# A change to a kernel

A Trainium2 kernel in raw Bass. Each change is traced through the code before it is run; then its result is given, and at the end why.

## The inputs

From the reference program:

~~~python
kernel_name = 'mk_perceiver_d1_seqx_r2_e246e9'
~~~

The reference program's inputs, by name, type and shape:

~~~text
x: float32 [8, 64, 512]
ctx_1024: float32 [8, 1601, 512]
L0_xattn_Wq: float32 [512, 512]
L0_xattn_bq: float32 [512]
L0_xattn_Wk: float32 [512, 512]
L0_xattn_bk: float32 [512]
L0_xattn_Wv: float32 [512, 512]
L0_xattn_bv: float32 [512]
L0_xattn_Wo: float32 [512, 512]
L0_xattn_bo: float32 [512]
L0_attn_Wk: float32 [512, 64]
L0_attn_Wv: float32 [512, 64]
L0_attn_Wq: float32 [8, 512, 64]
L0_attn_Wp: float32 [512, 512]
L0_attn_bp: float32 [512]
L0_ffn_rW: float32 [512, 8]
L0_ffn_rb: float32 [8]
L0_ffn_W1: float32 [8, 512, 2048]
L0_ffn_b1: float32 [8, 2048]
L0_ffn_W2: float32 [8, 2048, 512]
L0_ffn_b2: float32 [8, 512]
L0_ffn_sW1: float32 [2, 512, 2048]
L0_ffn_sb1: float32 [2, 2048]
L0_ffn_sW2: float32 [2, 2048, 512]
L0_ffn_sb2: float32 [2, 512]
~~~

## The kernel

This version passes the check below. Parts that the changes do not touch are left out, as marked.

~~~python
from contextlib import ExitStack
import concourse.bass as bass
from concourse import mybir
F32 = mybir.dt.float32
F32R = mybir.dt.float32r
U32 = mybir.dt.uint32
I32 = mybir.dt.int32
ALU = mybir.AluOpType
ACT = mybir.ActivationFunctionType
AX = mybir.AxisListType
P = 128
D = 512
NB = 8
NQ = 64
SKV = 1601
PARTS = [(0, 384), (384, 384), (768, 384), (1152, 449)]
WID = 450
EPS = 1e-5
XSCALE = float(32) ** -0.5
ASCALE = float(512) ** -0.5
NE = 8
HID = 2048
class Engine:
    def __init__(self, name, sem):
        self.name, self.sem, self.n, self.ops, self.seen = name, sem, 0, [], {}
    def wait(self, *marks):
        for m in marks:
            if m is None:
                continue
            sem, value = m
            if self.seen.get(id(sem), 0) >= value:
                continue
            self.seen[id(sem)] = value
            self.ops.append(lambda e, sem=sem, value=value: e.wait_ge(sem, value))
    def do(self, fn):
        self.ops.append(fn)
    def mark(self, fn):
        self.n += 1
        sem = self.sem
        self.ops.append(lambda e: fn(e).then_inc(sem, 1))
        return (sem, self.n)
    def emit(self, e):
        for op in self.ops:
            op(e)
class Landing:
    def __init__(self, sem):
        self.sem, self.n = sem, 0
    def load(self, q, dst, src):
        self.n += 16
        sem = self.sem
        q.do(lambda e: e.dma_start(dst, src).then_inc(sem, 16))
        return (sem, self.n)
def build(nc, x, ctx0, ctx1, ctx2, ctx3, wq, bq, wk, bk, wv, bv, wo, bo, ak, av, aq, ap_, abp, rw, rb,
# ... lines 54 to 56 left out
    with st:
        def sb(name, shape, dt=F32):
            return st.enter_context(nc.sbuf_tensor(name, shape, dt))
        def sem(name):
            return st.enter_context(nc.semaphore(name))
        PE, DVE, AC, PL, SP = (Engine(n, sem("done_" + n)) for n in ("pe", "dve", "act", "pool", "sp"))
        def landing(name):
            return Landing(sem("load_" + name))
        bank = [st.enter_context(nc.psum_tensor(f"bank{i}", [P, 512], F32)) for i in range(8)]
        sc2 = None
        NR = 5
        ident = sb("ident", [P, P])
        mask = sb("mask", [P, 64])
        iota8 = sb("iota8", [P, 8])
        iota8i = sb("iota8i", [P, 8], I32)
        epsb = sb("epsb", [P, 1])
        xres = sb("xres", [P, 4, D])
        xn = sb("xn", [P, 4, D])
        xT = sb("xT", [P, 4, D])
# ... lines 76 to 85 left out
        rbt = sb("rbt", [P, 8])
        rwt = sb("rwt", [P, 4, 8])
        b1t = sb("b1t", [P, 10, 16])
        b2t = sb("b2t", [10, D])
        akt = sb("akt", [P, 4, 64])
        avt = sb("avt", [P, 4, 128])
        part1 = ExitStack()
        def sb1(name, shape, dt=F32):
            return part1.enter_context(nc.sbuf_tensor(name, shape, dt))
# ... lines 95 to 103 left out
        wqt = sb1("wqt", [P, 4, D])
        wot = sb1("wot", [P, 4, D])
# ... lines 106 to 124 left out
        c_sm = landing("small")
        m_sm = None
        def load_ctx(i):
            b, s = divmod(i, 4)
            n = PARTS[s][1]
            ctx_loaded[i] = c_ctx[i % 2].load(SP, ctxt[:, i % 2, 0:4 * n], ctxs[s][b])
# ... lines 131 to 133 left out
        for dst, src in ((bqt, bq), (bkt, bk), (bvt, bv), (bot, bo), (bpt, abp), (rbt, rb), (rwt, rw),
                         (b1t, b1), (b2t, b2), (akt, ak), (avt, av)):
            m_sm = c_sm.load(SP, dst[:], src)
        c_wo = landing("wo")
        m_wo = c_wo.load(SP, wot[:], wo)
        c_aw = landing("aw")
        z = PL.mark(lambda e: e.memset(ident[:], 0.0))
        PL.wait(z)
        z = m_id = PL.mark(lambda e: e.affine_select(out=ident[:], in_=ident[:], compare_op=ALU.not_equal, fill=1.0,
                                                 base=0, pattern=[[-1, P]], channel_multiplier=1))
        PL.wait(z)
        z = PL.mark(lambda e: e.memset(mask[:], 0.0))
        PL.wait(z)
        z = PL.mark(lambda e: e.affine_select(out=mask[0:64, :], in_=mask[0:64, :], compare_op=ALU.is_ge, fill=-1e30,
                                          base=0, pattern=[[-1, 64]], channel_multiplier=1))
        PL.wait(z)
        m_mask = PL.mark(lambda e: e.affine_select(out=mask[64:128, :], in_=mask[64:128, :], compare_op=ALU.is_ge,
                                                   fill=-1e30, base=0, pattern=[[-1, 64]], channel_multiplier=1))
        PL.wait(m_mask)
        m_io = PL.mark(lambda e: e.iota(iota8i[:], pattern=[[1, 8]], base=0, channel_multiplier=0))
        PL.wait(m_io)
        m_q0 = PL.mark(lambda e: e.memset(qblk[:], 0.0))
        PL.wait(m_q0)
        PL.wait(m_q0)
        z = PL.mark(lambda e: e.memset(sel[:], 0.0))
        for h in range(4):
            PL.wait(z)
            z = m_sel = PL.mark(lambda e, h=h: e.memset(sel[:, h, 32 * h:32 * h + 32], 1.0))
        for t_ in (cxh, cxl):
            for u in range(2):
                m_pad = DVE.mark(lambda e, t_=t_, u=u: e.memset(t_[:, u, :, 449:450].bitcast(F32), 0.0))
        m_eps = DVE.mark(lambda e: e.memset(epsb[:], EPS))
        DVE.wait(m_io)
        m_iota = DVE.mark(lambda e: e.tensor_copy(iota8[:], iota8i[:]))
        def layernorm(src, srcs_ready, ident_ready, banks, bank_free):
            for t in range(4):
                DVE.wait(srcs_ready[t])
                m = DVE.mark(lambda e, t=t: e.bn_stats(stats[:, t, :], src[:, t, :]))
            DVE.wait(m)
            for t in range(4):
                m = DVE.mark(lambda e, t=t: e.bn_aggr(mv[:, t, :], stats[:, t, :]))
            AC.wait(m, m_eps)
            m = AC.mark(lambda e: e.activation(sd[:], mv[:, :, 1], ACT.Sqrt, bias=epsb[:, 0:1]))
            DVE.wait(m)
            m = DVE.mark(lambda e: e.reciprocal(rstd[:], sd[:]))
            DVE.wait(m)
            ms = []
            for t in range(4):
                ms.append(DVE.mark(lambda e, t=t: e.tensor_scalar(xn[:, t, :], src[:, t, :], mv[:, t, 0:1],
                                                                  rstd[:, t:t + 1], ALU.subtract, ALU.mult)))
            PE.wait(ident_ready)
            done = []
            for c in range(4):
                PE.wait(bank_free[c])
                for t in range(4):
                    PE.wait(ms[t])
                    f = lambda e, c=c, t=t: e.transpose(banks[c][:, t * P:(t + 1) * P],
                                                        xn[:, t, c * P:(c + 1) * P], ident[:])
                    if t == 3:
                        m = PE.mark(f)
                    else:
                        PE.do(f)
                E = (AC, DVE)[c % 2]
                E.wait(m)
                if E is AC:
                    done.append(E.mark(lambda e, c=c: e.copy(xT[:, c, :], banks[c][:])))
                else:
                    done.append(E.mark(lambda e, c=c: e.tensor_copy(xT[:, c, :], banks[c][:])))
            return done, ms
# ... lines 203 to 222 left out
        DVE.wait(m_sm)
        for t in range(4):
            m_xr = DVE.mark(lambda e, t=t: e.tensor_tensor(xres[:, t, :], xres[:, t, :], bot[:], ALU.add))
        def split(hi, lo, src, ready, E_lo):
            AC.wait(*ready)
            mh = AC.mark(lambda e: e.copy(hi, src))
            E_lo.wait(*ready, mh)
            ml_ = E_lo.mark(lambda e: e.tensor_tensor(lo, src, hi.bitcast(F32), ALU.subtract))
            return mh, ml_
# ... lines 232 to 236 left out
        def split_ctx(i):
            s, u = i % 4, i % 2
            n = PARTS[s][1]
            src = ctxt[:, u, 0:4 * n].rearrange("p (c k) -> p c k", c=4)
            mh, ml_ = split(cxh[:, u, :, 0:n], cxl[:, u, :, 0:n], src,
                            [ctx_loaded[i], cx_free[u], m_pad], PL)
            cx_ready[i] = (mh, ml_)
            if i + 2 < 4 * NB:
                SP.wait(ml_)
                load_ctx(i + 2)
# ... lines 247 to 261 left out
        def take_pj():
            i = pj_n[0] % 2
            pj_n[0] += 1
            return i
# ... lines 266 to 307 left out
        PER = len(chunks) // NB
# ... lines 309 to 375 left out
        def batch_out(b, m):
            y = b % 2
            md = dacc_m[0]
            for hb, E in ((0, DVE), (1, AC)):
                E.wait(m, cU_free[y])
                src = po[hb][:, :].rearrange("p (g h q) -> p g h q", g=2, h=4)
                for h in range(4):
                    r = slice(32 * h, 32 * h + 32)
                    cp = (lambda e, o, i_: e.copy(o, i_)) if E is AC else (lambda e, o, i_: e.tensor_copy(o, i_))
                    f = lambda e, cp=cp, r=r, h=h, src=src, hb=hb: cp(e, cU[r, y, 2 * hb:2 * hb + 2, :],
                                                                      src[r, :, h, :])
                    mm = E.mark(f)
                po_free[hb] = mm
            def tail():
                j = take_pj()
                PE.wait(pj_free[j], md, m_sel)
                dv = dacc[:, y, :].rearrange("p (g h q) -> p g h q", g=4, h=4)
                for h in range(4):
                    f = lambda e, h=h: e.matmul(pj[j][:, 0:256], sel[:, h, :], dv[:, :, h, :],
                                                start=(h == 0), stop=(h == 3))
                    m = PE.mark(f) if h == 3 else PE.do(f)
                dacc_free[y] = m
                DVE.wait(m, cT_free[0] if y == 0 else None)
                pj_free[j] = m = DVE.mark(lambda e: e.reciprocal(rden, pj[j][:, 0:256]))
                DVE.wait(m, *po_free_of)
                m = DVE.mark(lambda e: e.tensor_tensor(cU[:, y, :, :], cU[:, y, :, :],
                                                       rden.rearrange("p (g q) -> p g q", g=4), ALU.mult))
                DVE.wait(m, m_sm)
                m = DVE.mark(lambda e: e.tensor_tensor(cT[:, :, 64 * y:64 * y + 64], cU[:, y, :, :], bvt[:],
                                                       ALU.add))
                cU_free[y] = m
                return m
            def tail2(m):
                if b % 2:
                    t = b // 2
                    i2 = take_pj()
                    PE.wait(pj_free[i2], m, m_wo)
                    for kk in range(4):
                        f = lambda e, kk=kk: e.matmul(pj[i2][:], cT[:, kk, :], wot[:, kk, :],
                                                      start=(kk == 0), stop=(kk == 3))
                        mo = PE.mark(f) if kk == 3 else PE.do(f)
                    cT_free[0] = mo
                    DVE.wait(mo, m_xr)
                    x2_ready[t] = pj_free[i2] = DVE.mark(lambda e: e.tensor_tensor(
                        xres[:, t, :], pj[i2][:], xres[:, t, :], ALU.add))
            po_free_of = list(po_free)
            tail = (tail, tail2)
            return tail
# ... lines 424 to 459 left out
        p1_end = x2_ready[3]
        ln2, _ = layernorm(xres, x2_ready, m_id, bank[2:6], [sc_free[0][0], sc_free[0][1], sc_free[1][0], sc_free[1][1]])
        ring = sb("ring", [P, NR, 2048])
        part2 = ExitStack()
        def sb2(name, shape, dt=F32):
            return part2.enter_context(nc.sbuf_tensor(name, shape, dt))
# ... lines 466 to 472 left out
        oT = sb2("oT", [P, 2048])[:]
        SP.wait(p1_end)
        c_aw.load(SP, aqt[:], aq)
        m_aw = c_aw.load(SP, apt[:], ap_)
        mx = sb2("mx", [P, 32])
        rs = sb2("rs", [P, 32])
        PE.wait(m_aw, m_sm)
        last_pe = m
        PE.wait(pj_free[0])
# ... lines 482 to 488 left out
        bfree = {2: ln2[0], 3: ln2[1], 4: ln2[2], 5: ln2[3], 6: po_free[0], 7: po_free[1]}
        mq2 = [None] * 8
        for h in range(8):
# ... lines 492 to 497 left out
            E = (AC, DVE)[h % 2]
# ... lines 499 to 571 left out
        bfree[0], bfree[1] = mk2, mv2
        mo_ = []
        for b in range(8):
# ... lines 575 to 579 left out
            E = (DVE, AC)[b % 2]
# ... lines 581 to 591 left out
        x3_ready = []
# ... lines 593 to 606 left out
        ln3, _ = layernorm(xres, x3_ready, m_id, bank[0:4], [bfree[i] for i in range(4)])
        part2.close()
        gates = sb("gates", [P, 4, 8])
        top = sb("top", [P, 4, 8])
        tidx = sb("tidx", [P, 4, 8], U32)
        tif = sb("tif", [P, 4, 8])
        pr = sb("pr", [P, 4, 4])
        wts = sb("wts", [P, 4, 10])
        wtm = sb("wtm", [P, 4, 8])
        wT = sb("wT", [10, 512])[:]
        PE.wait(bfree[4])
        for t in range(4):
            for c in range(4):
                PE.wait(ln3[c])
                f = lambda e, t=t, c=c: e.matmul(bank[4][:, 8 * t:8 * t + 8], xT[:, c, 128 * t:128 * t + 128],
                                                 rwt[:, c, :], start=(c == 0), stop=(c == 3))
                m = PE.mark(f) if c == 3 else PE.do(f)
        DVE.wait(m)
        m = DVE.mark(lambda e: e.tensor_tensor(gates[:], bank[4][:, 0:32].rearrange("p (t e) -> p t e", t=4),
                                               rbt[:].unsqueeze(1).to_broadcast([P, 4, 8]), ALU.add))
        bfree[4] = m
        DVE.wait(m)
        for t in range(4):
            m = DVE.mark(lambda e, t=t: e.max(top[:, t, :], gates[:, t, :]))
        DVE.wait(m)
        for t in range(4):
            m = DVE.mark(lambda e, t=t: e.max_index(tidx[:, t, :], top[:, t, :], gates[:, t, :]))
        DVE.wait(m)
        DVE.do(lambda e: e.tensor_copy(tif[:], tidx[:]))
        m = DVE.mark(lambda e: e.tensor_tensor(pr[:, :, 0], top[:, :, 1], top[:, :, 0], ALU.subtract))
        AC.wait(m)
        m = AC.mark(lambda e: e.activation(pr[:, :, 1], pr[:, :, 0], ACT.Exp))
        DVE.wait(m)
        m = DVE.mark(lambda e: e.tensor_scalar(pr[:, :, 2], pr[:, :, 1], 1.0, None, ALU.add))
        DVE.wait(m)
        m = DVE.mark(lambda e: e.reciprocal(pr[:, :, 2], pr[:, :, 2]))
        DVE.wait(m)
        m = DVE.mark(lambda e: e.tensor_tensor(pr[:, :, 3], pr[:, :, 2], pr[:, :, 1], ALU.mult))
        m0 = DVE.mark(lambda e: e.memset(wts[:], 0.5))
        DVE.wait(m, m0)
        for t in range(4):
            DVE.mark(lambda e, t=t: e.tensor_scalar(wts[:, t, 0:8], iota8[:], tif[:, t, 0:1], pr[:, t, 2:3],
                                                    ALU.is_equal, ALU.mult))
            m = DVE.mark(lambda e, t=t: e.tensor_scalar(wtm[:, t, :], iota8[:], tif[:, t, 1:2], pr[:, t, 3:4],
                                                        ALU.is_equal, ALU.mult))
        DVE.wait(m)
        m_w = DVE.mark(lambda e: e.tensor_tensor(wts[:, :, 0:8], wts[:, :, 0:8], wtm[:], ALU.add))
        PE.wait(m_w, bfree[5])
        for t in range(4):
            f = lambda e, t=t: e.transpose(bank[5][0:10, 128 * t:128 * t + 128], wts[:, t, :], ident[:])
            m = PE.mark(f) if t == 3 else PE.do(f)
        AC.wait(m)
        m_wT = bfree[5] = AC.mark(lambda e: e.copy(wT, bank[5][0:10, :]))
        hT = sb("hT", [P, 16, 512])
        ring_land = [landing(f"ring{i}") for i in range(NR)]
        ring_free = [None] * NR
        units = [(e, kind, q) for e in range(10) for q in range(4) for kind in (0, 1)]
        loaded = {}
        def load_unit(n):
            e, kind, q = units[n]
            s = n % NR
            SP.wait(ring_free[s])
            src = (w1, w2)[kind][e, q]
            loaded[units[n]] = (s, ring_land[s].load(SP, ring[:, s, :], src))
        for n in range(NR):
            load_unit(n)
        nload = [NR]
        def unit_done(m):
            n = nload[0]
            s = n % NR
            ring_free[s] = m
            if n < len(units):
                load_unit(n)
            nload[0] += 1
        hfree = [ln3[0], ln3[1], ln3[2], ln3[3]]
        yfree = [bfree[4], bfree[5], bfree[6], bfree[7]]
        for t in range(4):
            PE.wait(yfree[t], m_wT)
            m = PE.mark(lambda e, t=t: e.matmul(bank[4 + t][:], wT[:, 128 * t:128 * t + 128], b2t[:],
                                                start=True, stop=True))
            DVE.wait(m)
            yfree[t] = acc_m = DVE.mark(lambda e, t=t: e.tensor_tensor(xres[:, t, :], bank[4 + t][:], xres[:, t, :],
                                                                       ALU.add))
        h_done = {}
        hT_free = {}
        AC.wait(m_aw)
        def hid(e_, j):
            q, jj = divmod(j, 4)
            s, ml = loaded[e_, 0, q]
            b_ = j % 4
            PE.wait(hfree[b_], ml)
            wv_ = ring[:, s, :].rearrange("p (c h) -> p c h", c=4)
            for c in range(4):
                f = lambda e, c=c: e.matmul(bank[b_][:], wv_[:, c, 128 * jj:128 * jj + 128], xT[:, c, :],
                                            start=(c == 0), stop=(c == 3))
                m = PE.mark(f) if c == 3 else PE.do(f)
            if jj == 3:
                unit_done(m)
            AC.wait(m, hT_free.get(j))
            h_done[e_, j] = hfree[b_] = AC.mark(lambda e: e.activation(hT[:, j, :], bank[b_][:], ACT.Gelu,
                                                                      bias=b1t[:, e_, j:j + 1]))
        def down(e_, j):
            q, jj = divmod(j, 4)
            s, ml = loaded[e_, 1, q]
            PE.wait(ml, h_done[e_, j])
            wv_ = ring[:, s, :].rearrange("p (c h) -> p c h", c=4)
            for t in range(4):
                if j == 0:
                    PE.wait(yfree[t])
                f = lambda e, t=t: e.matmul(bank[4 + t][:], hT[:, j, 128 * t:128 * t + 128], wv_[:, jj, :],
                                            start=(j == 0), stop=(j == 15))
                m = PE.mark(f) if (t == 3 or j == 15) else PE.do(f)
                if j == 15:
                    DVE.wait(m, acc_m)
                    yfree[t] = DVE.mark(lambda e, t=t: e.scalar_tensor_tensor(
                        xres[:, t, :], bank[4 + t][:], wts[:, t, e_:e_ + 1], xres[:, t, :], ALU.mult, ALU.add))
            hT_free[j] = m
            if jj == 3:
                unit_done(m)
        order = [(e_, j) for e_ in range(10) for j in range(16)]
        LAG = 3
        for n in range(len(order) + LAG):
            if n < len(order):
                hid(*order[n])
            if n >= LAG:
                if n - LAG > 0 and order[n - LAG][1] == 0:
                    for t in range(4):
                        DVE.wait(yfree[t])
                down(*order[n - LAG])
        c_out = landing("out")
        for t in range(4):
            SP.wait(yfree[t])
            mo = c_out.load(SP, out[t], xres[:, t, :])
        SP.wait(mo)
        block = st.enter_context(nc.Block())
        block.tensor(PE.emit)
# ... lines 743 to 746 left out
def kernel(**inputs):
# ... lines 748 to 752 left out
    def rows(w):
        return c(w.reshape(4, P, -1).transpose(1, 0, 2))
    def spread(v):
        return c(np.broadcast_to(v.reshape(1, -1), (P, v.size)))
    ctxT = a["ctx_1024"].transpose(0, 2, 1).reshape(NB, 4, P, SKV).transpose(0, 2, 1, 3)
    arrays = {"x": c(a["x"].reshape(4, P, D).transpose(1, 0, 2))}
# ... lines 759 to 775 left out
    w1 = np.concatenate([a["L0_ffn_W1"], a["L0_ffn_sW1"]])
    arrays["w1"] = c(w1.reshape(10, 4, P, 4, 512).transpose(0, 3, 2, 1, 4)).reshape(10, 4, P, 2048)
    b1 = np.concatenate([a["L0_ffn_b1"], a["L0_ffn_sb1"]])
    arrays["b1"] = c(b1.reshape(10, 16, P).transpose(2, 0, 1))
    w2 = np.concatenate([a["L0_ffn_W2"], a["L0_ffn_sW2"]])
# ... lines 781 to 783 left out
    args = {k: nc.dram_tensor("in_" + k, v.shape, mybir.dt.from_np(v.dtype), kind="ExternalInput").ap()
            for k, v in arrays.items()}
    o = nc.dram_tensor("out_0", (4, P, D), F32, kind="ExternalOutput").ap()
# ... lines 787 to 790 left out
~~~

## The check

Each version is built for the chip and then run in the instruction-level simulator with its race detector on. The run must end, and the outputs must be finite and agree with the reference within bounds. A version can fail by a data race, a semaphore race, a deadlock, NaN or inf, wrong values, a read of memory that it has not written, or a refusal by the build. The simulator fills memory that was never written with NaN and refuses most reads of bytes that still belong to an earlier tile.

## Change 1, to the kernel above

~~~diff
--- before.py
+++ after.py
@@ -3,6 +3,7 @@
 from concourse import mybir
 F32 = mybir.dt.float32
 F32R = mybir.dt.float32r
+BF16 = mybir.dt.bfloat16
 U32 = mybir.dt.uint32
 I32 = mybir.dt.int32
 ALU = mybir.AluOpType
@@ -39,9 +40,19 @@
         sem = self.sem
         self.ops.append(lambda e: fn(e).then_inc(sem, 1))
         return (sem, self.n)
-    def emit(self, e):
-        for op in self.ops:
-            op(e)
+    def when(self, cond):
+        self.outer = self.ops
+        self.ops = []
+        self.outer.append((cond, self.ops))
+    def always(self):
+        self.ops = self.outer
+    def emit(self, e, ops=None):
+        for op in self.ops if ops is None else ops:
+            if isinstance(op, tuple):
+                with e.If(op[0]()):
+                    self.emit(e, op[1])
+            else:
+                op(e)
 class Landing:
     def __init__(self, sem):
         self.sem, self.n = sem, 0
@@ -64,11 +75,11 @@
             return Landing(sem("load_" + name))
         bank = [st.enter_context(nc.psum_tensor(f"bank{i}", [P, 512], F32)) for i in range(8)]
         sc2 = None
-        NR = 5
+        NR = 9
         ident = sb("ident", [P, P])
         mask = sb("mask", [P, 64])
         iota8 = sb("iota8", [P, 8])
-        iota8i = sb("iota8i", [P, 8], I32)
+        iotai = sb("iotai", [P, 256], I32)
         epsb = sb("epsb", [P, 1])
         xres = sb("xres", [P, 4, D])
         xn = sb("xn", [P, 4, D])
@@ -85,7 +96,11 @@
         bpt = sb("bpt", [P, D])
         rbt = sb("rbt", [P, 8])
         rwt = sb("rwt", [P, 4, 8])
-        b1t = sb("b1t", [P, 10, 16])
+        b1s = sb("b1s", [P, 2, 16])
+        iota128 = sb("iota128", [P, P])
+        kio = sb("kio", [P, 15, 8])
+        tri = sb("tri", [P, P], BF16)
+        ones = sb("ones", [P, P], BF16)
         b2t = sb("b2t", [10, D])
         akt = sb("akt", [P, 4, 64])
         avt = sb("avt", [P, 4, 128])
@@ -102,7 +117,7 @@
         kT = sb1("kT", [P, 2, 4, WID])
         vv = sb1("vv", [P, 2, 4, D])
         wqt = sb1("wqt", [P, 4, D])
-        wot = sb1("wot", [P, 4, D])
+        wot = wqt
         qblk = sb1("qblk", [P, 4, NB, 256])
         tt = sb1("tt", [P, 2, 1024])
         ss = sb1("ss", [P, 2, 1024])
@@ -132,10 +147,9 @@
         m_wv = c_wv.load(SP, wvt[:], wv)
         load_ctx(1)
         for dst, src in ((bqt, bq), (bkt, bk), (bvt, bv), (bot, bo), (bpt, abp), (rbt, rb), (rwt, rw),
-                         (b1t, b1), (b2t, b2), (akt, ak), (avt, av)):
-            m_sm = c_sm.load(SP, dst[:], src)
+                         (b1s[:, 0, :], b1[8]), (b1s[:, 1, :], b1[9]), (b2t, b2), (akt, ak), (avt, av)):
+            m_sm = c_sm.load(SP, dst[:] if hasattr(dst, "name") else dst, src)
         c_wo = landing("wo")
-        m_wo = c_wo.load(SP, wot[:], wo)
         c_aw = landing("aw")
         z = PL.mark(lambda e: e.memset(ident[:], 0.0))
         PL.wait(z)
@@ -150,7 +164,16 @@
         m_mask = PL.mark(lambda e: e.affine_select(out=mask[64:128, :], in_=mask[64:128, :], compare_op=ALU.is_ge,
                                                    fill=-1e30, base=0, pattern=[[-1, 64]], channel_multiplier=1))
         PL.wait(m_mask)
-        m_io = PL.mark(lambda e: e.iota(iota8i[:], pattern=[[1, 8]], base=0, channel_multiplier=0))
+        z = PL.mark(lambda e: e.memset(ones[:], 1.0))
+        PL.wait(z)
+        z = PL.mark(lambda e: e.memset(tri[:], 1.0))
+        PL.wait(z)
+        z = PL.mark(lambda e: e.affine_select(out=tri[:], in_=tri[:], compare_op=ALU.is_ge, fill=0.0,
+                                              base=-1, pattern=[[1, P]], channel_multiplier=-1))
+        PL.wait(z)
+        z = PL.mark(lambda e: e.iota(iotai[:, 0:P], pattern=[[1, P]], base=0, channel_multiplier=0))
+        PL.wait(z)
+        m_io = PL.mark(lambda e: e.iota(iotai[:, P:P + 120], pattern=[[1, 15], [0, 8]], base=0, channel_multiplier=0))
         PL.wait(m_io)
         m_q0 = PL.mark(lambda e: e.memset(qblk[:], 0.0))
         PL.wait(m_q0)
@@ -164,7 +187,9 @@
                 m_pad = DVE.mark(lambda e, t_=t_, u=u: e.memset(t_[:, u, :, 449:450].bitcast(F32), 0.0))
         m_eps = DVE.mark(lambda e: e.memset(epsb[:], EPS))
         DVE.wait(m_io)
-        m_iota = DVE.mark(lambda e: e.tensor_copy(iota8[:], iota8i[:]))
+        DVE.do(lambda e: e.tensor_copy(iota8[:], iotai[:, 0:8]))
+        DVE.do(lambda e: e.tensor_copy(iota128[:], iotai[:, 0:P]))
+        m_iota = DVE.mark(lambda e: e.tensor_copy(kio[:], iotai[:, P:P + 120].rearrange("p (k e) -> p k e", e=8)))
         def layernorm(src, srcs_ready, ident_ready, banks, bank_free):
             for t in range(4):
                 DVE.wait(srcs_ready[t])
@@ -220,6 +245,8 @@
                     qblk[r, g, :, 64 * h:64 * h + 64], bk_[r, :].rearrange("p (b q) -> p b q", b=NB),
                     ACT.Identity, bias=bqs[r, g:g + 1], scale=XSCALE))
             q_done.append(mq)
+        SP.wait(m)
+        m_wo = c_wo.load(SP, wot[:], wo)
         DVE.wait(m_sm)
         for t in range(4):
             m_xr = DVE.mark(lambda e, t=t: e.tensor_tensor(xres[:, t, :], xres[:, t, :], bot[:], ALU.add))
@@ -457,9 +484,29 @@
         tail = batch_out(NB - 1, m)
         tail[1](tail[0]())
         part1.close()
+        NBLK = 15
+        regs = {}
         p1_end = x2_ready[3]
         ln2, _ = layernorm(xres, x2_ready, m_id, bank[2:6], [sc_free[0][0], sc_free[0][1], sc_free[1][0], sc_free[1][1]])
         ring = sb("ring", [P, NR, 2048])
+        ring_land = [landing(f"ring{i}") for i in range(NR)]
+        ring_free = {}
+        units = [("s", e, q, kind) for e in (8, 9) for q in range(4) for kind in (0, 1)]
+        units += [("r", k, q, kind) for k in range(NBLK) for kind in (0, 1) for q in range(4)]
+        number = {u: n for n, u in enumerate(units)}
+        loaded = {}
+        def load_unit(u):
+            n = number[u]
+            what, k, q, kind = u
+            SP.wait(ring_free[units[n - NR]] if n >= NR else p1_end)
+            src = (w1, w2)[kind]
+            land = ring_land[n % NR]
+            if what == "s":
+                loaded[u] = land.load(SP, ring[:, n % NR, :], src[k, q])
+            else:
+                land.n += 16
+                SP.do(lambda e: e.dma_start(ring[:, n % NR, :], src[regs["e", k], q]).then_inc(land.sem, 16))
+                loaded[u] = (land.sem, land.n)
         part2 = ExitStack()
         def sb2(name, shape, dt=F32):
             return part2.enter_context(nc.sbuf_tensor(name, shape, dt))
@@ -474,6 +521,8 @@
         SP.wait(p1_end)
         c_aw.load(SP, aqt[:], aq)
         m_aw = c_aw.load(SP, apt[:], ap_)
+        for u in units[:NR]:
+            load_unit(u)
         mx = sb2("mx", [P, 32])
         rs = sb2("rs", [P, 32])
         PE.wait(m_aw, m_sm)
@@ -604,138 +653,363 @@
             m = DVE.mark(lambda e, t=t, bi=bi: e.tensor_tensor(xres[:, t, :], bank[bi][:], xres[:, t, :], ALU.add))
             bfree[bi] = m
             x3_ready.append(m)
+        p2_end = x3_ready[3]
         ln3, _ = layernorm(xres, x3_ready, m_id, bank[0:4], [bfree[i] for i in range(4)])
         part2.close()
+        wT = sb("wT", [10, 512])
+        G = sb("G", [P, 2, 4, P])
+        GA = xT[:, 0, :].rearrange("p (t k) -> p t k", t=4)
+        GB = xT[:, 1, :].rearrange("p (t k) -> p t k", t=4)
+        GwT = xT[:, 2:4, :].rearrange("p a (t k) -> p a t k", t=4)
+        xg = sb("xg", [P, 2, 4, P])
+        b1r = sb("b1r", [P, NBLK, 16])
         gates = sb("gates", [P, 4, 8])
         top = sb("top", [P, 4, 8])
         tidx = sb("tidx", [P, 4, 8], U32)
         tif = sb("tif", [P, 4, 8])
         pr = sb("pr", [P, 4, 4])
         wts = sb("wts", [P, 4, 10])
-        wtm = sb("wtm", [P, 4, 8])
-        wT = sb("wT", [10, 512])[:]
-        PE.wait(bfree[4])
+        oh = sb("oh", [P, 2, 4, 8])
+        ohw = sb("ohw", [P, 2, 4, 8])
+        sel8 = sb("sel8", [P, 4, 8], BF16)
+        cnt = sb("cnt", [P, 8])
+        nbk = sb("nbk", [P, 2, 8])
+        ends = sb("ends", [P, 3, 8])
+        base = sb("base", [P, 8])
+        gsl = sb("gsl", [P, 4, 8])
+        gse = sb("gse", [P, 2, 4, 8])
+        gs = sb("gs", [P, 2, 4])
+        gsk = sb("gsk", [P, 2, 2, 4])
+        kcmp = sb("kcmp", [P, 15, 8])
+        kexp = sb("kexp", [P, 16])
+        kint = sb("kint", [P, 16], I32)
+        part3 = ExitStack()
+        def sb3(name, shape, dt=F32):
+            return part3.enter_context(nc.sbuf_tensor(name, shape, dt))
+        xTh = sb3("xTh", [P, 4, D], F32R)
+        xTl = sb3("xTl", [P, 4, D], F32R)
+        wsh = sb3("wsh", [P, 3, 2048], F32R)
+        wsl = sb3("wsl", [P, 3, 2048], F32R)
+        hr = sb3("hr", [P, 2, D])
+        hh = sb3("hh", [P, 4, D], F32R)
+        hl = sb3("hl", [P, 4, D], F32R)
+        ws_ready, ws_free = {}, {}
+        def split_unit(n):
+            if n >= 16:
+                return
+            u = units[n]
+            x_ = n % 3
+            ready = [loaded[u], p2_end] + ([ws_free[n - 3]] if n >= 3 else [])
+            mh, ml_ = split(wsh[:, x_, :], wsl[:, x_, :], ring[:, n % NR, :], ready, DVE)
+            ws_ready[n] = (mh, ml_)
+            ring_free[u] = ml_
+            if units[n + NR][0] == "s":
+                load_unit(units[n + NR])
+        x_split = []
+        for c in range(4):
+            AC.wait(ln3[c])
+            mh = AC.mark(lambda e, c=c: e.copy(xTh[:, c, :], xT[:, c, :]))
+            DVE.wait(mh, ln3[c])
+            x_split += [mh, DVE.mark(lambda e, c=c: e.tensor_tensor(xTl[:, c, :], xT[:, c, :],
+                                                                    xTh[:, c, :].bitcast(F32), ALU.subtract))]
         for t in range(4):
             for c in range(4):
                 PE.wait(ln3[c])
-                f = lambda e, t=t, c=c: e.matmul(bank[4][:, 8 * t:8 * t + 8], xT[:, c, 128 * t:128 * t + 128],
+                f = lambda e, t=t, c=c: e.matmul(bank[2][:, 8 * t:8 * t + 8], xT[:, c, 128 * t:128 * t + 128],
                                                  rwt[:, c, :], start=(c == 0), stop=(c == 3))
                 m = PE.mark(f) if c == 3 else PE.do(f)
-        DVE.wait(m)
-        m = DVE.mark(lambda e: e.tensor_tensor(gates[:], bank[4][:, 0:32].rearrange("p (t e) -> p t e", t=4),
-                                               rbt[:].unsqueeze(1).to_broadcast([P, 4, 8]), ALU.add))
-        bfree[4] = m
-        DVE.wait(m)
+        m_gates = m
+        split_unit(0)
+        split_unit(1)
+        def dve(fn, *waits):
+            DVE.wait(chain[0], *waits)
+            chain[0] = DVE.mark(fn)
+            return chain[0]
+        chain = [None]
+        def route1():
+            b_free2 = dve(lambda e: e.tensor_tensor(gates[:], bank[2][:, 0:32].rearrange("p (t e) -> p t e", t=4),
+                                                    rbt[:].unsqueeze(1).to_broadcast([P, 4, 8]), ALU.add), m_gates)
+            for t in range(4):
+                dve(lambda e, t=t: e.max(top[:, t, :], gates[:, t, :]))
+            for t in range(4):
+                dve(lambda e, t=t: e.max_index(tidx[:, t, :], top[:, t, :], gates[:, t, :]))
+            m = dve(lambda e: e.tensor_tensor(pr[:, :, 0], top[:, :, 1], top[:, :, 0], ALU.subtract))
+            AC.wait(m)
+            me = AC.mark(lambda e: e.activation(pr[:, :, 1], pr[:, :, 0], ACT.Exp))
+            dve(lambda e: e.tensor_copy(tif[:], tidx[:]))
+            for n_ in range(2):
+                dve(lambda e, n_=n_: e.tensor_tensor(oh[:, n_, :, :], iota8[:].unsqueeze(1).to_broadcast([P, 4, 8]),
+                                                     tif[:, :, n_:n_ + 1].to_broadcast([P, 4, 8]), ALU.is_equal))
+            m_sel8 = dve(lambda e: e.tensor_tensor(sel8[:], oh[:, 0, :, :], oh[:, 1, :, :], ALU.add))
+            dve(lambda e: e.tensor_scalar(pr[:, :, 2], pr[:, :, 1], 1.0, None, ALU.add), me)
+            dve(lambda e: e.reciprocal(pr[:, :, 2], pr[:, :, 2]))
+            dve(lambda e: e.tensor_tensor(pr[:, :, 3], pr[:, :, 2], pr[:, :, 1], ALU.mult))
+            for n_ in range(2):
+                dve(lambda e, n_=n_: e.tensor_tensor(ohw[:, n_, :, :], oh[:, n_, :, :],
+                                                     pr[:, :, 2 + n_:3 + n_].to_broadcast([P, 4, 8]), ALU.mult))
+            dve(lambda e: e.memset(wts[:], 0.5))
+            m_w = dve(lambda e: e.tensor_tensor(wts[:, :, 0:8], ohw[:, 0, :, :], ohw[:, 1, :, :], ALU.add))
+            PE.wait(m_sel8, b_free2, m_io)
+            for t in range(4):
+                for t_ in range(t + 1):
+                    f = lambda e, t=t, t_=t_: e.matmul(bank[2][:, 8 * t:8 * t + 8], (tri if t_ == t else ones)[:],
+                                                       sel8[:, t_, :], start=(t_ == 0), stop=(t_ == t))
+                    PE.do(f)
+            for t_ in range(4):
+                f = lambda e, t_=t_: e.matmul(bank[2][:, 32:40], ones[:], sel8[:, t_, :], start=(t_ == 0),
+                                              stop=(t_ == 3))
+                m_pos = PE.mark(f) if t_ == 3 else PE.do(f)
+            return m_pos, m_w
+        def route2(m_pos, m_w):
+            PE.wait(m_w, ln3[3])
+            for t in range(4):
+                f = lambda e, t=t: e.transpose(bank[3][0:10, 128 * t:128 * t + 128], wts[:, t, :], ident[:])
+                m = PE.mark(f) if t == 3 else PE.do(f)
+            AC.wait(m)
+            m_wT = AC.mark(lambda e: e.copy(wT[:], bank[3][0:10, :]))
+            dve(lambda e: e.tensor_copy(cnt[:], bank[2][:, 32:40]), m_pos)
+            dve(lambda e: e.tensor_scalar(nbk[:, 0, :], cnt[:], 0.0, None, ALU.is_gt))
+            for n_ in range(3):
+                dve(lambda e, n_=n_: e.scalar_tensor_tensor(nbk[:, (n_ + 1) % 2, :], cnt[:], 128.0 * (n_ + 1),
+                                                            nbk[:, n_ % 2, :], ALU.is_gt, ALU.add))
+            src = nbk[:, 1, :]
+            for n_, d in enumerate((1, 2, 4)):
+                dve(lambda e, n_=n_, d=d, src=src: e.tensor_copy(ends[:, n_, 0:d], src[:, 0:d]))
+                dve(lambda e, n_=n_, d=d, src=src: e.tensor_tensor(ends[:, n_, d:8], src[:, d:8], src[:, 0:8 - d],
+                                                                   ALU.add))
+                src = ends[:, n_, :]
+            end = ends[:, 2, :]
+            dve(lambda e: e.tensor_tensor(kcmp[:], kio[:], end.unsqueeze(1).to_broadcast([P, 15, 8]), ALU.is_ge))
+            dve(lambda e: e.tensor_reduce(kexp[:, 0:15], kcmp[:], AX.X, ALU.add))
+            dve(lambda e: e.tensor_scalar(kexp[:, 0:15], kexp[:, 0:15], 7.0, None, ALU.min))
+            dve(lambda e: e.tensor_copy(kexp[:, 15:16], end[:, 7:8]))
+            m_int = dve(lambda e: e.tensor_copy(kint[:], kexp[:]))
+            dve(lambda e: e.tensor_tensor(base[:], end, nbk[:, 1, :], ALU.subtract))
+            m_b2 = dve(lambda e: e.scalar_tensor_tensor(gsl[:], base[:].unsqueeze(1).to_broadcast([P, 4, 8]), 128.0,
+                                                        bank[2][:, 0:32].rearrange("p (t e) -> p t e", t=4),
+                                                        ALU.mult, ALU.add))
+            dve(lambda e: e.tensor_tensor(gse[:], oh[:], gsl[:].unsqueeze(1).to_broadcast([P, 2, 4, 8]), ALU.mult))
+            dve(lambda e: e.tensor_reduce(gs[:], gse[:], AX.X, ALU.add))
+            for E in (SP, PE, AC, DVE):
+                E.wait(m_int)
+                E.do(lambda e, E=E: regs.__setitem__(("n", E.name), e.value_load(kint[0:1, 15:16], min_val=0,
+                                                                               max_val=NBLK)))
+            return m_wT, m_b2
+        bank3_free = [None]
+        G_free = [None, None]
+        xg_ready, gwt_ready = {}, {}
+        xg_free, gwt_free = [None, None], [None, None]
+        g_marks = {}
+        def build_G(k):
+            y = k % 2
+            dve(lambda e: e.tensor_scalar(gsk[:, y, :, :], gs[:], -128.0 * k, None, ALU.add))
+            io = iota128[:].unsqueeze(1).to_broadcast([P, 4, P])
+            for n_, X in ((0, GA), (1, GB)):
+                dve(lambda e, n_=n_, X=X: e.tensor_tensor(X, io, gsk[:, y, n_, :].unsqueeze(2).to_broadcast(
+                    [P, 4, P]), ALU.is_equal), gw_used[0])
+            mg = dve(lambda e: e.tensor_tensor(G[:, y, :, :], GA, GB, ALU.add), G_free[y])
+            for n_, X in ((0, GA), (1, GB)):
+                dve(lambda e, n_=n_, X=X: e.tensor_tensor(X, X, pr[:, :, 2 + n_:3 + n_].to_broadcast(
+                    [P, 4, P]), ALU.mult))
+            mw = dve(lambda e: e.tensor_tensor(GA, GA, GB, ALU.add))
+            g_marks[k] = (mg, mw)
+        gw_used = [m_gates]
+        def gather(k):
+            y = k % 2
+            mg, mw = g_marks[k]
+            PE.wait(mg, bank3_free[0])
+            for c in range(4):
+                for t in range(4):
+                    f = lambda e, c=c, t=t: e.matmul(bank[3][:, P * c:P * c + P], xn[:, t, P * c:P * c + P],
+                                                     G[:, y, t, :], start=(t == 0), stop=(t == 3))
+                    m = PE.mark(f) if (c == 3 and t == 3) else PE.do(f)
+            G_free[y] = m
+            DVE.wait(m, xg_free[y])
+            xg_ready[k] = bank3_free[0] = DVE.mark(lambda e: e.tensor_copy(
+                xg[:, y, :, :], bank[3][:].rearrange("p (c k) -> p c k", c=4)))
+        def turn(k):
+            y = k % 2
+            PE.wait(g_marks[k][1], bank3_free[0])
+            for t in range(4):
+                f = lambda e, t=t: e.transpose(bank[3][:, P * t:P * t + P], GA[:, t, :], ident[:])
+                m = PE.mark(f) if t == 3 else PE.do(f)
+            gw_used[0] = m
+            AC.wait(m, gwt_free[y])
+            gwt_ready[k] = bank3_free[0] = AC.mark(lambda e: e.copy(
+                GwT[:, y, :, :], bank[3][:].rearrange("p (c k) -> p c k", c=4)))
+        def load_block(k):
+            if k >= NE:
+                SP.when(lambda k=k: regs["n", "sp"] > k)
+            SP.do(lambda e: regs.__setitem__(("e", k), e.value_load(kint[0:1, k:k + 1], min_val=0, max_val=7)))
+            m = b1_land[k]
+            SP.do(lambda e: e.dma_start(b1r[:, k, :], b1[regs["e", k]]).then_inc(m.sem, 16))
+            for kind in (0, 1):
+                for q in range(4):
+                    load_unit(("r", k, q, kind))
+            if k >= NE:
+                SP.always()
+        b1_land = [landing(f"b1_{k}") for k in range(NBLK)]
+        hfree = [ln3[0], ln3[1]]
+        h_done, hb_free = {}, {}
+        order = [(e_, j) for e_ in range(2) for j in range(16)]
+        def hid(n):
+            e_, j = order[n]
+            q, jj = divmod(j, 4)
+            un = number["s", 8 + e_, q, 0]
+            b_, r_ = n % 2, n % 4
+            PE.wait(hfree[b_], *ws_ready[un], *x_split)
+            k_ = 0
+            for c in range(4):
+                for w_, x_ in ((wsh, xTh), (wsh, xTl), (wsl, xTh)):
+                    f = lambda e, c=c, w_=w_, x_=x_, k_=k_: e.matmul(
+                        bank[b_][:], w_[:, un % 3, 512 * c + 128 * jj:512 * c + 128 * jj + 128], x_[:, c, :],
+                        start=(k_ == 0), stop=(k_ == 11))
+                    m = PE.mark(f) if k_ == 11 else PE.do(f)
+                    k_ += 1
+            if jj == 3:
+                ws_free[un] = m
+            AC.wait(m, h_done.get(n - 2))
+            hfree[b_] = mg = AC.mark(lambda e: e.activation(hr[:, n % 2, :], bank[b_][:], ACT.Gelu,
+                                                            bias=b1s[:, e_, j:j + 1]))
+            DVE.wait(mg, hb_free.get(n - 4))
+            mh = DVE.mark(lambda e: e.tensor_copy(hh[:, r_, :], hr[:, n % 2, :]))
+            DVE.wait(mh)
+            h_done[n] = DVE.mark(lambda e: e.tensor_tensor(hl[:, r_, :], hr[:, n % 2, :], hh[:, r_, :].bitcast(F32),
+                                                           ALU.subtract))
+            return un if jj == 3 else None
+        def down(n):
+            e_, j = order[n]
+            q, jj = divmod(j, 4)
+            un = number["s", 8 + e_, q, 1]
+            r_ = n % 4
+            PE.wait(*ws_ready[un], h_done[n])
+            if n == 0:
+                PE.wait(*[bfree[i] for i in range(4, 8)])
+            for t in range(4):
+                for k_, (h_, w_) in enumerate(((hh, wsh), (hh, wsl), (hl, wsh))):
+                    f = lambda e, t=t, k_=k_, h_=h_, w_=w_: e.matmul(
+                        bank[4 + t][:], h_[:, r_, P * t:P * t + P], w_[:, un % 3, 512 * jj:512 * jj + 512],
+                        start=(n == 0 and k_ == 0), stop=(n == 31 and k_ == 2))
+                    m = PE.mark(f) if k_ == 2 else PE.do(f)
+                if n == 31:
+                    y_done.append(m)
+            hb_free[n] = m
+            if jj == 3:
+                ws_free[un] = m
+            return un if jj == 3 else None
+        y_done = []
+        split_unit(2)
+        m_pos, m_w = route1()
+        nsplit = 3
+        LAG = 3
+        for n in range(32 + LAG):
+            d1 = hid(n) if n < 32 else None
+            if n == 1:
+                m_wT, m_b2 = route2(m_pos, m_w)
+                load_block_at = True
+            if n == 3:
+                build_G(0)
+            if n == 6:
+                bank3_free[0] = m_wT
+                gather(0)
+                turn(0)
+            if d1 is not None and nsplit - 3 in ws_free:
+                split_unit(nsplit)
+                nsplit += 1
+            d2 = down(n - LAG) if n >= LAG else None
+            while nsplit < 16 and nsplit - 3 in ws_free:
+                split_unit(nsplit)
+                nsplit += 1
+        xr_done = []
         for t in range(4):
-            m = DVE.mark(lambda e, t=t: e.max(top[:, t, :], gates[:, t, :]))
-        DVE.wait(m)
+            DVE.wait(y_done[t])
+            xr_done.append(DVE.mark(lambda e, t=t: e.scalar_tensor_tensor(xres[:, t, :], bank[4 + t][:], 0.5,
+                                                                          xres[:, t, :], ALU.mult, ALU.add)))
+            PE.wait(xr_done[t], m_wT)
+            PE.do(lambda e, t=t: e.matmul(bank[4 + t][:], wT[:, P * t:P * t + P], b2t[:], start=True, stop=True,
+                                          skip_group_check=True))
+        part3.close()
+        hTr = sb("hTr", [P, 2, 16, P])
+        ysb = sb("ysb", [P, 2, D])
+        hfree = [hfree[0], hfree[1]]
+        y_free = [m_b2]
+        ht_free = [None, None]
+        ys_free = [None, None]
+        def routed(k):
+            y = k % 2
+            if k + 1 < NBLK:
+                build_G(k + 1)
+            hd = []
+            for q in range(4):
+                u = ("r", k, q, 0)
+                un = number[u]
+                b_ = q % 2
+                PE.wait(hfree[b_], loaded[u], xg_ready[k])
+                for jj in range(4):
+                    for c in range(4):
+                        f = lambda e, jj=jj, c=c, un=un, b_=b_: e.matmul(
+                            bank[b_][:, P * jj:P * jj + P],
+                            ring[:, un % NR, 512 * c + P * jj:512 * c + P * jj + P], xg[:, y, c, :],
+                            start=(c == 0), stop=(c == 3))
+                        m = PE.mark(f) if (jj == 3 and c == 3) else PE.do(f)
+                ring_free[u] = m
+                AC.wait(m, ht_free[y], (b1_land[k].sem, 16))
+                for jj in range(4):
+                    j = 4 * q + jj
+                    f = lambda e, jj=jj, j=j, b_=b_: e.activation(hTr[:, y, j, :], bank[b_][:, P * jj:P * jj + P],
+                                                                  ACT.Gelu, bias=b1r[:, k, j:j + 1])
+                    mh = AC.mark(f) if jj == 3 else AC.do(f)
+                hfree[b_] = mh
+                hd.append(mh)
+            xg_free[y] = m
+            PE.wait(y_free[0])
+            for q in range(4):
+                u = ("r", k, q, 1)
+                un = number[u]
+                PE.wait(loaded[u], hd[q])
+                for jj in range(4):
+                    j = 4 * q + jj
+                    f = lambda e, j=j, jj=jj, un=un: e.matmul(bank[2][:], hTr[:, y, j, :],
+                                                              ring[:, un % NR, 512 * jj:512 * jj + 512],
+                                                              start=(j == 0), stop=(j == 15))
+                    m = PE.mark(f) if jj == 3 else PE.do(f)
+                ring_free[u] = m
+            ht_free[y] = m
+            AC.wait(m, ys_free[y])
+            y_free[0] = my = AC.mark(lambda e: e.copy(ysb[:, y, :], bank[2][:]))
+            if k + 1 < NBLK:
+                gather(k + 1)
+                turn(k + 1)
+            PE.wait(my, gwt_ready[k])
+            for t in range(4):
+                f = lambda e, t=t: e.matmul(bank[4 + t][:], GwT[:, y, t, :], ysb[:, y, :], start=False, stop=True,
+                                            skip_group_check=True)
+                m = PE.mark(f) if t == 3 else PE.do(f)
+            gwt_free[y] = ys_free[y] = m
+        for u in [u for u in units if u[0] == "r"]:
+            n = number[u]
+            loaded[u] = (ring_land[n % NR].sem, 16 * (n // NR + 1))
+        for E in (AC, DVE):
+            E.wait(y_done[3], xr_done[3])
+        for k in range(NBLK):
+            if k >= NE:
+                for E in (PE, AC, DVE):
+                    E.when(lambda k=k, E=E: regs["n", E.name] > k)
+            routed(k)
+            if k >= NE:
+                for E in (PE, AC, DVE):
+                    E.always()
+        for k in range(NBLK):
+            load_block(k)
+        s_end, s_fin = sem("routed_done"), sem("sum_done")
+        PE.do(lambda e: e.drain().then_inc(s_end, 1))
+        DVE.do(lambda e: e.wait_ge(s_end, 1))
         for t in range(4):
-            m = DVE.mark(lambda e, t=t: e.max_index(tidx[:, t, :], top[:, t, :], gates[:, t, :]))
-        DVE.wait(m)
-        DVE.do(lambda e: e.tensor_copy(tif[:], tidx[:]))
-        m = DVE.mark(lambda e: e.tensor_tensor(pr[:, :, 0], top[:, :, 1], top[:, :, 0], ALU.subtract))
-        AC.wait(m)
-        m = AC.mark(lambda e: e.activation(pr[:, :, 1], pr[:, :, 0], ACT.Exp))
-        DVE.wait(m)
-        m = DVE.mark(lambda e: e.tensor_scalar(pr[:, :, 2], pr[:, :, 1], 1.0, None, ALU.add))
-        DVE.wait(m)
-        m = DVE.mark(lambda e: e.reciprocal(pr[:, :, 2], pr[:, :, 2]))
-        DVE.wait(m)
-        m = DVE.mark(lambda e: e.tensor_tensor(pr[:, :, 3], pr[:, :, 2], pr[:, :, 1], ALU.mult))
-        m0 = DVE.mark(lambda e: e.memset(wts[:], 0.5))
-        DVE.wait(m, m0)
-        for t in range(4):
-            DVE.mark(lambda e, t=t: e.tensor_scalar(wts[:, t, 0:8], iota8[:], tif[:, t, 0:1], pr[:, t, 2:3],
-                                                    ALU.is_equal, ALU.mult))
-            m = DVE.mark(lambda e, t=t: e.tensor_scalar(wtm[:, t, :], iota8[:], tif[:, t, 1:2], pr[:, t, 3:4],
-                                                        ALU.is_equal, ALU.mult))
-        DVE.wait(m)
-        m_w = DVE.mark(lambda e: e.tensor_tensor(wts[:, :, 0:8], wts[:, :, 0:8], wtm[:], ALU.add))
-        PE.wait(m_w, bfree[5])
-        for t in range(4):
-            f = lambda e, t=t: e.transpose(bank[5][0:10, 128 * t:128 * t + 128], wts[:, t, :], ident[:])
-            m = PE.mark(f) if t == 3 else PE.do(f)
-        AC.wait(m)
-        m_wT = bfree[5] = AC.mark(lambda e: e.copy(wT, bank[5][0:10, :]))
-        hT = sb("hT", [P, 16, 512])
-        ring_land = [landing(f"ring{i}") for i in range(NR)]
-        ring_free = [None] * NR
-        units = [(e, kind, q) for e in range(10) for q in range(4) for kind in (0, 1)]
-        loaded = {}
-        def load_unit(n):
-            e, kind, q = units[n]
-            s = n % NR
-            SP.wait(ring_free[s])
-            src = (w1, w2)[kind][e, q]
-            loaded[units[n]] = (s, ring_land[s].load(SP, ring[:, s, :], src))
-        for n in range(NR):
-            load_unit(n)
-        nload = [NR]
-        def unit_done(m):
-            n = nload[0]
-            s = n % NR
-            ring_free[s] = m
-            if n < len(units):
-                load_unit(n)
-            nload[0] += 1
-        hfree = [ln3[0], ln3[1], ln3[2], ln3[3]]
-        yfree = [bfree[4], bfree[5], bfree[6], bfree[7]]
-        for t in range(4):
-            PE.wait(yfree[t], m_wT)
-            m = PE.mark(lambda e, t=t: e.matmul(bank[4 + t][:], wT[:, 128 * t:128 * t + 128], b2t[:],
-                                                start=True, stop=True))
-            DVE.wait(m)
-            yfree[t] = acc_m = DVE.mark(lambda e, t=t: e.tensor_tensor(xres[:, t, :], bank[4 + t][:], xres[:, t, :],
-                                                                       ALU.add))
-        h_done = {}
-        hT_free = {}
-        AC.wait(m_aw)
-        def hid(e_, j):
-            q, jj = divmod(j, 4)
-            s, ml = loaded[e_, 0, q]
-            b_ = j % 4
-            PE.wait(hfree[b_], ml)
-            wv_ = ring[:, s, :].rearrange("p (c h) -> p c h", c=4)
-            for c in range(4):
-                f = lambda e, c=c: e.matmul(bank[b_][:], wv_[:, c, 128 * jj:128 * jj + 128], xT[:, c, :],
-                                            start=(c == 0), stop=(c == 3))
-                m = PE.mark(f) if c == 3 else PE.do(f)
-            if jj == 3:
-                unit_done(m)
-            AC.wait(m, hT_free.get(j))
-            h_done[e_, j] = hfree[b_] = AC.mark(lambda e: e.activation(hT[:, j, :], bank[b_][:], ACT.Gelu,
-                                                                      bias=b1t[:, e_, j:j + 1]))
-        def down(e_, j):
-            q, jj = divmod(j, 4)
-            s, ml = loaded[e_, 1, q]
-            PE.wait(ml, h_done[e_, j])
-            wv_ = ring[:, s, :].rearrange("p (c h) -> p c h", c=4)
-            for t in range(4):
-                if j == 0:
-                    PE.wait(yfree[t])
-                f = lambda e, t=t: e.matmul(bank[4 + t][:], hT[:, j, 128 * t:128 * t + 128], wv_[:, jj, :],
-                                            start=(j == 0), stop=(j == 15))
-                m = PE.mark(f) if (t == 3 or j == 15) else PE.do(f)
-                if j == 15:
-                    DVE.wait(m, acc_m)
-                    yfree[t] = DVE.mark(lambda e, t=t: e.scalar_tensor_tensor(
-                        xres[:, t, :], bank[4 + t][:], wts[:, t, e_:e_ + 1], xres[:, t, :], ALU.mult, ALU.add))
-            hT_free[j] = m
-            if jj == 3:
-                unit_done(m)
-        order = [(e_, j) for e_ in range(10) for j in range(16)]
-        LAG = 3
-        for n in range(len(order) + LAG):
-            if n < len(order):
-                hid(*order[n])
-            if n >= LAG:
-                if n - LAG > 0 and order[n - LAG][1] == 0:
-                    for t in range(4):
-                        DVE.wait(yfree[t])
-                down(*order[n - LAG])
+            DVE.do(lambda e, t=t: e.tensor_tensor(xres[:, t, :], bank[4 + t][:], xres[:, t, :],
+                                                  ALU.add).then_inc(s_fin, 1))
         c_out = landing("out")
         for t in range(4):
-            SP.wait(yfree[t])
+            SP.do(lambda e, t=t: e.wait_ge(s_fin, t + 1))
             mo = c_out.load(SP, out[t], xres[:, t, :])
         SP.wait(mo)
         block = st.enter_context(nc.Block())
@@ -776,7 +1050,7 @@
     w1 = np.concatenate([a["L0_ffn_W1"], a["L0_ffn_sW1"]])
     arrays["w1"] = c(w1.reshape(10, 4, P, 4, 512).transpose(0, 3, 2, 1, 4)).reshape(10, 4, P, 2048)
     b1 = np.concatenate([a["L0_ffn_b1"], a["L0_ffn_sb1"]])
-    arrays["b1"] = c(b1.reshape(10, 16, P).transpose(2, 0, 1))
+    arrays["b1"] = c(b1.reshape(10, 16, P).transpose(0, 2, 1))
     w2 = np.concatenate([a["L0_ffn_W2"], a["L0_ffn_sW2"]])
     arrays["w2"] = c(w2.reshape(10, 4, 4, P, 512).transpose(0, 1, 3, 2, 4)).reshape(10, 4, P, 2048)
     arrays["b2"] = c(np.concatenate([a["L0_ffn_b2"], a["L0_ffn_sb2"]]))
~~~

### Trace

1. The diff, hunk by hunk.
 - `BF16`; `Engine.when/always/emit` nest ops under `e.If`.
 - `NR` 5 to 9; `iota8i` becomes `iotai` [P,256]; `b1t` becomes `b1s`; new `iota128`, `kio`, `tri`, `ones`; `wot = wqt`.
 - Small loads use `b1[8]`, `b1[9]`; the `wo` load moves behind `SP.wait(m)`.
 - Pool builds `ones`, `tri` and two iotas; DVE converts them.
 - The ring, its landings and the first nine unit loads move before phase 2.
 - The FFN is rewritten: gates into `bank[2]`, routing, `GA/GB/GwT` laid over `xT`, shared experts split in F32R, fifteen routed blocks (from 8 on conditional), final sum under `s_end`/`s_fin`.
 - Host: `b1` becomes (10, P, 16).

2. Space. Ring 9*8192 = 73728. Part 3: `xTh/xTl` 16384, `wsh/wsl` 49152, `hr` 4096, `hh/hl` 16384, together 86016. `wT` 2048, `G` 4096, `xg` 4096, `b1r` 960, the small tiles 2624. These make 173568. The printed persistent tiles add 35364, giving 208932 of about 212992. Lines 76 to 85 hold other tiles in part, so the total cannot be formed. About 4 KB remain for them; no refusal follows from the printed lines.

3. `wot = wqt`: the load waits `m`, whose defining line is among lines 203 to 222. It stands after the query projection loop; the printed lines do not decide it further. `PE.wait(pj_free[i2], m, m_wo)` guards the output projection's reads.

4. Ring over part 1 bytes: first loads take `ring_free[units[n - NR]] if n >= NR else p1_end`. `p1_end` is `x2_ready[3]`, behind the last `cT`/`wot` matmul. Landing counts: unit 0 gives 16 on slot 0, unit 9 gives 32, unit 135 gives 16*(135//9+1) = 256, matching the increments in order. Closed.

5. Shared unit order. `hid(8)` needs `ws_ready[4]`; `split_unit(4)` needs `ws_free[1]`, set by `down(3)` at n=6, so it exists. At n=7 `ws_free[2]` permits unit 5; `down(8)` at n=11 uses it. At the end, unit 15 needs `ws_free[12]`, set at n=27, and `down(28)` runs at n=31. No missing key. SP waits `m_int` after loading units 9 to 11; `m_int` needs only routing work and units 0 to 2, so no cycle appears.

6. Routing arithmetic. `tri[p,j]` is 1 where j-p-1 >= 0, so the matmul counts earlier tokens. `nbk` ends in index 1 after three alternating steps. 1024 assignments over 8 experts give at least 8 blocks and at most 15, so blocks 0 to 7 run without a condition and `n > k` is a prefix. Values hold.

7. Does `build_G` overwrite `xT` chunks 0 and 1 while still read? The gates matmuls are covered by `gw_used = [m_gates]`; the Scalar engine's copies by `DVE.wait(mh, ln3[c])` in the `x_split` loop; `hid` reads `xTh/xTl`. `GwT` is written only after PE transposes that follow later DVE marks. Ordered.

8. Are the gates matmuls safe in `bank[2]`? The old code used `bank[4]` after `PE.wait(bfree[4])`. That wait is gone, and the destination is now `bank[2][:, 8 * t:8 * t + 8]`. The third LayerNorm is `layernorm(xres, x3_ready, m_id, bank[0:4], ...)`, so `banks[2]` is `bank[2]`: its four transposes fill 512 columns, and with c=2 `E = (AC, DVE)[c % 2]` is AC, which runs `e.copy(xT[:, c, :], banks[c][:])`, a read of the whole bank. That copy's mark is `ln3[2]`.

9. The PE stream after `layernorm`: the transposes for c=3, then no PE op until the gates loop, since `x_split` touches only AC and DVE. At t=0, c=0: `PE.wait(ln3[0])`, then a matmul with `start=True` into columns 0:8 of `bank[2]`. At c=1: `PE.wait(ln3[1])`, a second write there. Only at c=2 does `PE.wait(ln3[2])` come.

10. Could another wait already cover `ln3[2]`? `ln3[0]` is AC's earlier mark (c=0), one smaller than `ln3[2]`; `ln3[1]` and `ln3[3]` are DVE marks. `layernorm` makes PE wait only on `ident_ready`, `bank_free[c]` and `ms[t]`, all earlier than the copies. `Engine.seen` only skips waits. DVE's copy of c=1 waits for PE's c=1 transposes, not for AC. So nothing orders AC's read of `bank[2]` before the first two gates matmuls.

11. Is it also close in time? AC's copy 2 can begin once the c=2 transposes end; PE then has only four c=3 transposes before the c=0 matmul, whose `ln3[0]` wait is for the copy just ahead on AC. The same quadrants and bytes are involved on both sides. By the Trainium skill's PSUM page, a TensorE write and a ScalarE read of one bank and quadrant at once collide, with nothing in hardware arbitrating, and a semaphore guard per bank is required. The missing guard here is `ln3[2]` before c=0.

12. The remaining places. `bank[3]` in `route2` waits `ln3[3]`; `bank[0]`/`bank[1]` in `hid` wait `ln3[0]`, `ln3[1]`. `hTr` and `ysb` reuse part 3 bytes, closed by `E.wait(y_done[3], xr_done[3])` on AC. The final sum waits `s_end`, posted by a PE drain. The routed accumulation writes banks 4 to 7 with `start=False` after the `b2` matmul set their bits, and that matmul waits `xr_done[t]`.

13. Weighing. Space stays near the limit without a printed refusal, and no cycle or miscount was found. The unguarded write of `bank[2]` in the gates loop lies on the unconditional path before any routed work, and no semaphore orders it against AC's copy. The forecast is a data race reported on PSUM `bank[2]`, between PE's first gates matmuls and the c=2 evacuation copy.

Verdict before the run: it fails with a data race (chance of passing: 7 in 100).

### Result

The version failed with a data race.

~~~text
PsumBankConflict: PSUM bank conflict (core 0): Activation READ(bank2) and the earlier PE WRITE(bank2) both use PSUM bank 2, partitions 0-31, and nothing orders them: the earlier instruction is PE instruction #3854 and engine Activation is only synchronized with PE instructions through #3848.
Prior Instruction I-4354 :  PE Matmult wait:S[done_dve]>=577 out=[dt.float32@bank2_set:[[512, 128], [1, 8]]] in=[dt.float32@rwt_set+8:[[32, 128], [1, 8]], dt.float32@xT_set+512:[[2048, 128], [1, 128]]] start_tensor_calc=False stop_tensor_calc=False tile_size=(128, 128) tile_position=(0, 0) 
Current Instruction I-9942 : ACT TensorCopy wait:S[done_pe]>=604 out=[dt.float32@xT_set+1024:[[2048, 128], [1, 512]]] in=[dt.float32@bank2_set:[[512, 128], [1, 512]]]  update:S[done_act]++1
~~~

## Trying a fix

Steps 9 and 10 found it. PE #3854 reads `rwt_set+8` and `xT_set+512`, so it is the c=1 gates matmul, whose wait `done_dve>=577` is `ln3[1]`. Activation's reader writes `xT_set+1024`, hence c=2. PE must wait for `ln3[2]` before its first write to `bank[2]`.

~~~diff
--- before.py
+++ after.py
@@ -715,5 +715,5 @@
         for t in range(4):
             for c in range(4):
-                PE.wait(ln3[c])
+                PE.wait(*ln3)
                 f = lambda e, t=t, c=c: e.matmul(bank[2][:, 8 * t:8 * t + 8], xT[:, c, 128 * t:128 * t + 128],
                                                  rwt[:, c, :], start=(c == 0), stop=(c == 3))
~~~

Every evacuation copy now precedes the first gates matmul, so `bank[2]` is read in full before PE writes it. All four marks come from copies that depend only on earlier transposes, so no cycle arises, and no tile or count changes. `route2` and `hid` already guard `bank[3]`, `bank[0]` and `bank[1]`. The risk is a second fault that this one hid in the conditional blocks or the final sum; none shows in the printed lines. Chance of passing: 85 in 100.

The patched version passed the check.

The run confirms that the missing order was the fault and that the check finds nothing behind it; the patched version was not run on a chip. The patch cures the fault with slightly more order than needed: only `ln3[2]` was missing before c=0, but `ln3[1]` and `ln3[3]` are now awaited there too, so the first three gates matmuls can no longer overlap the c=3 copy. No part of the change is given up.

## Why change 1 failed

Two engines that use one PSUM bank and quadrant need an order between them, whatever columns each takes. That rule is the checker's, and it is the Trainium skill's too: by its PSUM page, a TensorE write and a ScalarE read there at once raise an error and can give the reader wrong data, so on a chip the copy into `xT` could take wrong values if the two accesses overlap. The matmuls also write columns 0:8, which the copy reads, so those columns could be overwritten before they are copied.

Before the change, the same loop wrote `bank[4]`, outside this LayerNorm, behind `PE.wait(bfree[4])`.

The trace in hindsight. The forecast was right. Steps 8 to 10 decided it: the gates' new bank, its reader, and the wait that comes only at c=2. Step 10 counted two unguarded matmuls; the message names the second. One statement in step 1 is false: the ring does not move, since `ring = sb("ring", [P, NR, 2048])` already stood before `part2`; only its landings and unit loads move. Nothing in the verdict rests on it. The space total of 208932 bytes, the landing count of 256, the split order and the block count all recount. Step 3 rested on left-out lines for `m`, and step 2 could not finish its sum. The patched version, which changes only one wait, shows that the build accepts the space and that the checker finds nothing further; neither says anything about the chip. The trace named no second fault.

To carry over. When a matmul's destination moves to another PSUM bank, check that the last use of that bank by another engine, in the quadrants that the matmul writes, is ordered before its first write; a wait placed for an operand chunk guards the bank only if it stands before that write and covers that use.
